# A change to a kernel

A Trainium2 kernel in raw Bass. Each change is traced through the code before it is run; then its result is given, and at the end why.

## The inputs

From the reference program:

~~~python
kernel_name = 'mk_gnn_preln_d4_gnn_r32_3507f9'
~~~

The reference program's inputs, by name, type and shape:

~~~text
x: float32 [3125, 256]
src: int32 [50000]
dst: int32 [50000]
edge_weight: float32 [50000]
edge_weight_n2: float32 [50000]
L0_gnn_W1: float32 [256, 512]
L0_gnn_b1: float32 [512]
L0_gnn_g1: float32 [512]
L0_gnn_bt1: float32 [512]
L0_gnn_W2: float32 [512, 256]
L0_gnn_b2: float32 [256]
L0_gnn_g2: float32 [256]
L0_gnn_bt2: float32 [256]
L0_gnn_eps_gin: float32 []
L1_gnn_gamma: float32 [256]
L1_gnn_beta: float32 [256]
L1_gnn_W_in: float32 [256, 256]
L1_gnn_b_in: float32 [256]
L1_gnn_W_out: float32 [256, 256]
L1_gnn_b_out: float32 [256]
L1_gnn_W_x2i: float32 [512, 512]
L1_gnn_b_x2i: float32 [512]
L1_gnn_W_h2h: float32 [256, 512]
L2_gnn_eps: float32 [1]
L2_gnn_W1: float32 [256, 256]
L2_gnn_b1: float32 [256]
L2_gnn_g1: float32 [256]
L2_gnn_be1: float32 [256]
L2_gnn_W2: float32 [256, 256]
L2_gnn_b2: float32 [256]
L2_gnn_g2: float32 [256]
L2_gnn_be2: float32 [256]
L3_gnn_W1: float32 [512, 512]
L3_gnn_b1: float32 [512]
L3_gnn_W2: float32 [512, 256]
L3_gnn_b2: float32 [256]
~~~

## The kernel

This version passes the check below. Parts that the changes do not touch are left out, as marked.

~~~python
import concourse.bass as bass
from concourse import mybir
from contextlib import ExitStack
P = 128
N = 3125
D = 256
E = 50000
EP = 125
EC = E // EP
NB = -(-N // P)
LAST = N - (NB - 1) * P
NP = NB * P
SP_IT = 5
CH_IT = 2 * SP_IT
# ... lines 15 to 21 stand in the diff
NT = -(-N // W)
LN_EPS = 1e-5
# ... lines 24 to 26 left out
SPLIT = 5
# ... lines 28 to 32 left out
PARTS = FIELDS - 2
assert PIT * COLS == EC
# ... lines 35 to 40 stand in the diff
FOLD_AT = 8
TU = 3
GTILES = -(-UNITS // TU)
assert UNITS * UNIT == NP and 2 * UNITS < ITERS and 2 * UNIT <= 512 and TU * UNIT <= 512
def rows(t):
    return LAST if t == NB - 1 else P
def width(n):
    return min(W, N - n * W)
def cols(n):
    return slice(n * W, n * W + width(n))
def ended_by(n):
    return [t for t in range(NB) if (t * P + rows(t) - 1) // W == n]
def groups_by(n):
    return [g for g in range(NB // GROUP) if ((g + 1) * GROUP * P - 1) // (TU * UNIT) == n]
def units(n):
    return slice(n * TU, min((n + 1) * TU, UNITS))
def unit_cols(n):
# ... lines 58 to 70 stand in the diff
        def sb(name, shape, dt):
            return ctx.enter_context(nc.sbuf_tensor(name, shape, dt))
        def sem(name):
# ... lines 74 to 84 stand in the diff
        Tm = Hm[:, 0:NB * D].rearrange("p (t f) -> p t f", t=NB)
        g0 = NB * D
        rowsbuf = Hm[:, g0:g0 + CH_IT * D].rearrange("p (c f) -> p c f", c=CH_IT)
        w0 = g0 + CH_IT * D
        Win = Hm[:, w0:w0 + 512].rearrange("p (k n) -> p k n", k=2)
        Wout = Hm[:, w0 + 512:w0 + 1024].rearrange("p (k n) -> p k n", k=2)
# ... lines 91 to 97 stand in the diff
        W1c = Wm[:, 0:512].rearrange("p (k n) -> p k n", k=2)
# ... lines 99 to 114 stand in the diff
        lnr = sb("lnr", [P, NB], f32)
        lnb = sb("lnb", [P, NB], f32)
# ... lines 117 to 165 left out
        part = [acc[:, 3 * NP + k * 4 * CHUNKS:3 * NP + (k + 1) * 4 * CHUNKS].rearrange("p (c r) -> p c r", r=4)
# ... lines 167 to 169 left out
        TTu = [TTm[:, k * N:k * N + NP] for k in range(2)]
        WT = [Hm[:, q * 512:(q + 1) * 512].rearrange("p (m n) -> p m n", m=2) for q in range(2)]
# ... lines 172 to 188 stand in the diff
                        ("L1_gnn_b_in", 2), ("L1_gnn_b_out", 2), ("L1_gnn_b_x2i", 4),
                        ("L2_gnn_b1", 2), ("L2_gnn_g1", 2), ("L2_gnn_be1", 2), ("L2_gnn_b2", 2),
# ... lines 191 to 193 left out
        eps_col = {0: at, 2: at + 1}
        NVEC = len(VCOL) + 2
# ... lines 196 to 208 stand in the diff
        w_loaded = sems("w_loaded", 4)
        b1_loaded = sem("b1_loaded")
        consts = sem("consts")
        stages_begun = sem("stages_begun")
# ... lines 213 to 226 left out
        merged = sem("merged")
        rec_loaded = sem("rec_loaded")
        filled = sems("filled", 8)
        emptied = sems("emptied", 8)
# ... lines 231 to 233 left out
        normed = sem("normed")
# ... lines 235 to 240 left out
        landed = sems("landed", SP_IT)
        hot = sem("hot")
        summed = sem("summed")
        added = sem("added")
        sums_clear = sem("sums_clear")
        last_clear = sem("last_clear")
# ... lines 247 to 250 left out
        u_ready = sem("u_ready")
        deg_stored = sem("deg_stored")
        rdeg_ready = sem("rdeg_ready")
        deg_loaded = sem("deg_loaded")
        parked = sem("parked")
# ... lines 256 to 266 stand in the diff
        out_stored = sem("out_stored")
        fills = [0] * 8
        jobs = {}
        def plan(stage, count, banks=range(8)):
            banks = list(banks)
            jobs[stage] = []
            for k in range(count):
                b = banks[k % len(banks)]
                fills[b] += 1
                jobs[stage].append((b, fills[b]))
# ... lines 277 to 283 left out
        plan("down0", 2 * NT)
        plan("back0", NB)
# ... lines 286 to 291 stand in the diff
        plan("up2", 2 * NT)
        plan("down2", 2 * NT)
# ... lines 294 to 301 left out
        def wait_filled(eng, stage, k):
            b, c = jobs[stage][k]
            eng.wait_ge(filled[b], c)
            return ps[b]
        def wait_emptied(eng, stage, k):
            b, c = jobs[stage][k]
            eng.wait_ge(emptied[b], c)
        def bank(stage, k):
            return jobs[stage][k][0]
        def block_starts(eng, o, row, first, count):
            at = row * CH_IT + first
            return nc.values_load_multi_w_load_instructions(
                blk_tab[o][:, ds(at, count)], engines=[eng], min_val=0, max_val=(NB - 1) * P,
                skip_runtime_bounds_check_because="a count of blocks times their nodes")[1]
        def iterations(eng, n, body, first=0):
            with eng.Fori(n * ITERS + first, (n + 1) * ITERS - 1) as i:
                body(i, False)
            body((n + 1) * ITERS - 1, True)
        def ahead(i, j, d, last):
            if j + d < SP_IT:
                return i, j + d
# ... lines 323 to 329 stand in the diff
            def edge_view(name):
                return a[name].rearrange("(p c) -> p c", p=EP)
# ... lines 332 to 335 left out
            nfull = NB - 1
# ... lines 337 to 355 left out
            def store_table(layer):
# ... lines 357 to 362 left out
                sp.dma_start(table[nfull * P:N, :], Tm[0:LAST, nfull, :]).then_inc(tab_written, 16)
            store_table(0)
            for k in range(SPLIT):
                sp.wait_ge(sc_done[k], 16 * (EC // SPLIT))
                sp.dma_start(recs[1][:, :, :] if k == 0 else part[k - 1],
                             recs_dram[k].rearrange("(p c) r -> p c r", p=P)).then_inc(rec_loaded, 16)
# ... lines 369 to 384 stand in the diff
            weight(W1c, "L2_gnn_W1", w_loaded[2])
            weight(W2c, "L2_gnn_W2", w_loaded[2])
            weight(W2e, "L3_gnn_W2", w_loaded[3])
            store_table(2)
# ... lines 389 to 410 stand in the diff
                for t in range(gidx * GROUP, (gidx + 1) * GROUP):
                    wait_emptied(sp, "back3", t)
                t0, t1 = gidx * GROUP, (gidx + 1) * GROUP
                full = min(t1, nfull)
                sp.dma_start(out[t0 * P:full * P, :].rearrange("(t p) f -> p t f", p=P),
                             xt[:, t0:full, :]).then_inc(out_stored, 16)
            sp.dma_start(out[nfull * P:N, :], xt[0:LAST, nfull, :]).then_inc(out_stored, 16)
            sp.wait_ge(out_stored, 16 * (NB // GROUP + 1))
        @block.gpsimd
        def _(pool):
# ... lines 421 to 428 left out
            nc.gpsimd.memset(zero16, 0.0).then_inc(consts, 1)
            nc.gpsimd.iota(iota_hi, [[1, CHUNKS]], base=0, channel_multiplier=0,
                           allow_small_or_imprecise_dtypes=True).then_inc(consts, 1)
            nc.gpsimd.iota(iota_lo, [[1, P]], base=0, channel_multiplier=0,
                           allow_small_or_imprecise_dtypes=True).then_inc(consts, 1)
            pool.wait_ge(consts, 9)
            nc.gpsimd.affine_select(out=ident[:, :], in_=ident[:, :], compare_op=ALU.not_equal, fill=1.0, base=0,
# ... lines 436 to 442 stand in the diff
                    pool.wait_ge(sc_staged[q], i + 1)
                    pool.sem_inc(stages_begun, 1)
                    for k in range(SC):
                        s = q * SC + k
                        if not isinstance(i, int) or s >= SPLIT:
                            pool.wait_ge(sc_done[k % SPLIT], 16 * (2 * q + k // SPLIT) + i * (32 * SC // SPLIT))
                            pool.sem_inc(stages_begun, 1)
# ... lines 450 to 453 left out
            def gather_pair(i, j, src, dst):
                pool.wait_ge(staged, i * SP_IT + j + 1)
                pool.sem_inc(stages_begun, 1)
                for c in (2 * j, 2 * j + 1):
                    pool.indirect_dma_start(
                        out=dst[:, c, :], out_offset=None, in_=src,
                        in_offset=bass.IndirectOffsetOnAxis(ap=stg_idx[:, c:c + 1], axis=0)
                    ).then_inc(landed[j], 16)
            def gathers(n, src, dst, first=0):
                with pool.Fori(n * ITERS + first, (n + 1) * ITERS) as i:
                    for j in range(SP_IT):
                        gather_pair(i, j, src, dst)
# ... lines 466 to 469 left out
            def all_filled(st):
                b, c = jobs[st][-1]
                pool.wait_ge(filled[b], c)
# ... lines 473 to 495 left out
            table_ready(2)
# ... lines 497 to 512 stand in the diff
                uses = 2 * SC // SPLIT
# ... lines 514 to 518 left out
                nc.scalar.copy(sst_rec[:, q * SC:(q + 1) * SC, :], erec[:, ds(c0, SC), :]).then_inc(sc_staged[q], 1)
# ... lines 520 to 557 left out
            def stage_pair(i, n, j):
                act.wait_ge(summed, i * CH_IT + 2 * j + 2)
                c0 = (i - n * ITERS) * CH_IT + 2 * j
                o = PASSES[n][0]
                nc.scalar.copy(stg_lw[:, 2 * j:2 * j + 2, :], recs[o][:, ds(c0, 2), 1:4])
                nc.scalar.copy(stg_idx[:, 2 * j:2 * j + 2], recs[o][:, ds(c0, 2), 0]).then_inc(staged, 1)
# ... lines 564 to 571 left out
            def take_products(st, bias, dst, nf):
                for n in range(NT):
                    for f in range(nf):
                        src = wait_filled(act, st, n * nf + f)
                        nc.scalar.activation(dst[:, f, cols(n)], src[:, 0:width(n)], ACT.Identity, bias=v(bias, f),
                                             scale=1.0).then_inc(emptied[bank(st, n * nf + f)], 1)
            def bn_deviation(k, nf):
                act.wait_ge(bn_var, k)
                nc.scalar.activation(bA[:, 0:nf], bmv[:, 0:nf, 1], ACT.Sqrt, bias=epst[:, 0:1],
                                     scale=1.0).then_inc(bn_std, 1)
                act.wait_ge(bn_ready, k)
            def scale_tiles(dst, nf, func):
                for n in range(NT):
# ... lines 585 to 591 stand in the diff
            stage_half(0, 1)
# ... lines 593 to 596 left out
            act.wait_ge(zero_filled, 16 * SPLIT)
# ... lines 598 to 636 left out
            last.then_inc(emptied[bank("turn1", 2)], 1)
            for q in range(2):
                with act.Fori(ITERS + FOLD_AT + 1 + q, ITERS + FOLD_AT + 2 + q) as i:
                    stage_iteration(i, 1)
                for k in range(2):
                    src = wait_filled(act, "fold1", 3 * q + k)
                    nc.scalar.activation(fold[q][:, k, :], src[:, :], ACT.Copy,
# ... lines 644 to 651 stand in the diff
                src = ps[5 + half][:, 0:2 * UNIT].rearrange("p (f n) -> p f n", f=2)
# ... lines 653 to 656 left out
                nc.scalar.copy(dst, src).then_inc(gates_kept, 1)
# ... lines 658 to 687 left out
            def take_q(t):
                src = wait_filled(act, "q3", t)
                if t >= QS:
                    act.wait_ge(q_stored[t % QS], 16 * (t // QS))
                nc.scalar.copy(qst[0:rows(t), t % QS, :], src[0:rows(t), :]).then_inc(emptied[bank("q3", t)], 1)
            for g in range(len(TG) + 1):
                if g < len(TG):
                    take_transpose(3, g)
# ... lines 696 to 735 stand in the diff
            def link(ins):
                nstep[0] += 1
                ins.then_inc(vstep, 1)
                dve.wait_ge(vstep, nstep[0])
# ... lines 740 to 838 left out
            def add_back(st, t):
                r = rows(t)
                src = wait_filled(dve, st, t)
                V.tensor_tensor(xt[0:r, t, :], xt[0:r, t, :], src[0:r, 0:D], ALU.add).then_inc(
                    emptied[bank(st, t)], 1)
# ... lines 844 to 851 left out
            def make_hot(i, j, wcol):
                dve.wait_ge(staged, i * SP_IT + j + 1)
                for c in (2 * j, 2 * j + 1):
                    if wcol is None:
                        last = V.tensor_scalar(oh[:, c, :], iota1[:, :], stg_lw[:, c, 0:1], None, ALU.is_equal)
                    else:
                        last = V.tensor_scalar(oh[:, c, :], iota1[:, :], stg_lw[:, c, 0:1], stg_lw[:, c, wcol:wcol + 1],
                                               ALU.is_equal, ALU.mult)
                last.then_inc(hot, 1)
            def add_chunk(i, c, dst, block0, slots):
                dve.wait_ge(summed, i * CH_IT + c + 1 + CH_IT)
                dve.wait_ge(added, i * CH_IT + c + SB)
                at = dst[:, 0:slots, ds(block0, P)]
                src = sum_bank(c)[:, 0:slots * P].rearrange("p (k n) -> p k n", k=slots)
                V.tensor_tensor(at, at, src, ALU.add).then_inc(added, 1)
# ... lines 867 to 922 left out
            def take_order():
# ... lines 924 to 929 left out
                V.tensor_tensor(recs[0][:, :, 2], recs[0][:, :, 2], p[4], ALU.add).then_inc(rec0_ready, 1)
            dve.sem_inc(added, SB)
            dve.sem_inc(joined, 2)
# ... lines 933 to 938 stand in the diff
            sort(1)
# ... lines 940 to 954 left out
            dve.wait_ge(sums_clear, 1)
            for k in range(SPLIT):
# ... lines 957 to 966 stand in the diff
                for f in range(2):
                    k = n * 2 + f
                    src = wait_filled(dve, "down0", k)
                    V.scalar_tensor_tensor(U[:, f, cols(n)], src[:, 0:width(n)], v("L0_gnn_b2", f), TT[:, f, cols(n)],
                                           ALU.add, ALU.add).then_inc(emptied[bank("down0", k)], 1)
                if n >= 1:
                    stats_of_tile("down0", U, 2, n - 1)
            link(stats_of_tile("down0", U, 2, NT - 1))
# ... lines 975 to 980 stand in the diff
                    last = V.bn_stats(bst[:, f, n, :], TT[:, f, cols(n)])
# ... lines 982 to 1016 left out
            V.tensor_tensor(W1e[:, 0:2, :], W1e[:, 0:2, :], W1e[:, 2:4, :], ALU.subtract).then_inc(wdiff, 1)
            stats_of("up2", H, 2)
            bn_scale(4, 2, "L2_gnn_g1", "L2_gnn_be1")
            stats_of("down2", U, 2)
# ... lines 1021 to 1035 stand in the diff
                    if t >= PFS:
                        dve.wait_ge(p_ready, t - PFS + 1)
# ... lines 1038 to 1090 stand in the diff
            def take_bank(st, k):
                b, c = jobs[st][k]
                if c > 1:
                    pe.wait_ge(emptied[b], c - 1)
                return ps[b]
            def done(ins, st, k):
                ins.then_inc(filled[bank(st, k)], 1)
# ... lines 1098 to 1150 left out
            def sum_pass(n, first=0, end=ITERS):
                with pe.Fori(n * ITERS + first, n * ITERS + end) as i:
                    for j in range(SP_IT):
                        sum_pair(i, j)
# ... lines 1155 to 1167 left out
            def down(st, w, nk, a0):
                for n in range(NT):
# ... lines 1170 to 1176 stand in the diff
            chunk_table(1, 0)
            counts(0, 2)
# ... lines 1179 to 1221 left out
            for q in range(2):
# ... lines 1223 to 1225 left out
                for k in range(3):
                    dst = take_bank("fold1", 3 * q + k)
                    for m in range(2):
                        if k < 2:
                            last = mm(dst[:, :], WT[q][:, m, k * P:(k + 1) * P], Wx2i[:, 2 * q + m, :],
                                      start=(m == 0), stop=(m == 1))
                        else:
# ... lines 1233 to 1243 stand in the diff
                    if j == 0:
# ... lines 1245 to 1298 left out
            for t in range(NB):
                rows_product("p3", t, 0)
# ... lines 1301 to 1349 stand in the diff
                back("back3", u_ready, lambda n: GTILES + 2 * (n + 1), ended_by(n - 1))
# ... lines 1351 to 1374 left out
~~~

## The check

Each version is built for the chip and then run in the instruction-level simulator with its race detector on. The run must end, and the outputs must be finite and agree with the reference within bounds. A version can fail by a data race, a semaphore race, a deadlock, NaN or inf, wrong values, a read of memory that it has not written, or a refusal by the build. The simulator fills memory that was never written with NaN and refuses most reads of bytes that still belong to an earlier tile. The race detector takes semaphore waits and drains, with what follows from them, as order. Queue order serves between TensorE's matmuls and transposes, except in the row-tile case below; on another engine it does not order a compute instruction's write after an earlier compute instruction's read, whatever the distance. It also counts as data races, when nothing orders them, two engines on one PSUM bank and 32-partition quadrant, reads included; two matmuls from different row tiles of one tiling mode into one bank and quadrant; and two Pool instructions in which different Q7 cores both read or both write the same 16 partitions, the cores being counted from each operand's start partition. A wait on an engine's compute instruction covers its earlier compute instructions. Most reads of SBUF or PSUM bytes last written under another tensor's name are refused, padding included.

## Change 1, to the kernel above

~~~diff
--- before.py
+++ after.py
@@ -15,7 +15,7 @@
 ITERS = -(-(E + NB * (P - 1)) // (P * CH_IT))
 CHUNKS = ITERS * CH_IT
 SB = 5
-assert CH_IT % SB == 0 and EP * EC == E
+assert CH_IT % SB == 0 and EP * EC == E and CHUNKS % (2 * CH_IT) == 0 and CHUNKS % 4 == 0
 LEAD = 2
 HID = 512
 W = 448
@@ -35,6 +35,10 @@
 MID = N // 2
 Q_FIRST = 16
 PFS = 3
+MKS = 2
+BODY = 2 * CH_IT
+PAIRS = CHUNKS // 2
+Q4 = 4
 GROUP = 5
 UNIT = 160
 UNITS = NP // UNIT
@@ -58,13 +62,14 @@
     return slice(n * TU * UNIT, min((n + 1) * TU * UNIT, NP))
 def gnn_kernel(nc, a, out):
     f32, bf16, f16, i32 = mybir.dt.float32, mybir.dt.bfloat16, mybir.dt.float16, mybir.dt.int32
+    f32r = mybir.dt.float32r
     ALU, ACT, AX = mybir.AluOpType, mybir.ActivationFunctionType, mybir.AxisListType
     ds = bass.ds
     table = nc.dram_tensor("table", [N, D], f32).ap()
     qtable = nc.dram_tensor("qtable", [N, HID], f32).ap()
     xpark = nc.dram_tensor("xpark", [N, D], f32).ap()
     degrow = nc.dram_tensor("degrow", [1, N], f32).ap()
-    rdegrow = nc.dram_tensor("rdegrow", [1, N], f32).ap()
+    loc_dram = nc.dram_tensor("loc_dram", [CHUNKS, P], bf16).ap()
     recs_dram = [nc.dram_tensor(f"recs_{k}", [P * CHUNKS, 4], f32).ap() for k in range(SPLIT)]
     ctx = ExitStack()
     with ctx:
@@ -74,11 +79,17 @@
             return ctx.enter_context(nc.semaphore(name))
         def sems(name, n):
             return [sem(f"{name}{k}") for k in range(n)]
-        x = sb("x", [P, NB * D], f32)
+        with ExitStack() as early:
+            acc = early.enter_context(nc.sbuf_tensor("acc", [P, 2 * 3 * NP], f32))
+            x = early.enter_context(nc.sbuf_tensor("x", [P, NB * D], f32))
+            rec1 = early.enter_context(nc.sbuf_tensor("rec1", [P, CHUNKS, 4], f32))
+        PT = sb("PT", [P, NB, 2, HID], f32r)
+        ohT = sb("ohT", [P, CH_IT, P], f32r)
+        rec1_rest = sb("rec1_rest", [P, 4 * CHUNKS - CH_IT * P], f32)
+        PTf = PT[:, :, :, :].rearrange("p b r f -> p (b r f)")
         xt = x[:, :].rearrange("p (t f) -> p t f", t=NB)
         TTm = sb("TT", [P, N + NP], f32)
         TT = TTm[:, 0:2 * N].rearrange("p (k n) -> p k n", k=2)
-        acc = sb("acc", [P, 2 * 3 * NP], f32)
         sums = [acc[:, o * 3 * NP:(o + 1) * 3 * NP].rearrange("p (k n) -> p k n", k=3) for o in range(2)]
         Hm = sb("H", [P, 4 * NP + 260], f32)
         H = Hm[:, 0:4 * NP].rearrange("p (k n) -> p k n", k=4)
@@ -91,7 +102,7 @@
         Wx2i = Hm[:, w0 + 1024:w0 + 3072].rearrange("p (k n) -> p k n", k=4)
         Wh2h = Hm[:, w0 + 3072:w0 + 4096].rearrange("p (k n) -> p k n", k=2)
         W1e = Hm[:, w0:w0 + 2048].rearrange("p (k n) -> p k n", k=4)
-        recs = [sb(f"rec{o}", [P, CHUNKS, 4], f32) for o in range(2)]
+        recs = [sb("rec0", [P, CHUNKS, 4], f32), rec1]
         Wm = sb("Wm", [P, 2048], f32)
         W1a = Wm[:, 0:1024].rearrange("p (k n) -> p k n", k=2)
         W2a = Wm[:, 1024:2048].rearrange("p (k n) -> p k n", k=4)
@@ -99,16 +110,22 @@
         W2c = Wm[:, 512:1024].rearrange("p (k n) -> p k n", k=2)
         W2e = Wm[:, 1024:2048].rearrange("p (k n) -> p k n", k=4)
         b1bc = Wm[:, 0:HID]
+        b2bc = Wm[:, HID:HID + D]
         oh = sb("oh", [P, CH_IT, P], f32)
         iota1 = sb("iota1", [P, P], f32)
         ident = sb("ident", [P, P], f32)
         identb = sb("identb", [P, P], bf16)
         ones = sb("ones", [P, P], f32)
         stg_idx = sb("stg_idx", [P, CH_IT], i32)
+        stg_row = sb("stg_row", [P, BODY], i32)
+        stg_loc = sb("stg_loc", [P, BODY], f32)
+        node_col = sb("node_col", [P, 1], f32)
         stg_lw = sb("stg_lw", [P, CH_IT, 3], f32)
         blk_tabs = sb("blk_tabs", [64, CHUNKS], i32)
         blk_tab = [blk_tabs[32 * o:32 * o + 1, :] for o in range(2)]
-        rdeg_sq = sb("rdeg_sq", [EP, N // EP], f32)
+        deg_col = sb("deg_col", [P, NB], f32)
+        rdeg_col = sb("rdeg_col", [P, NB], f32)
+        full_col = sb("full_col", [P, NB], f32)
         vec = sb("vec", [P, 48], f32)
         lnst = sb("lnst", [P, 2 * GROUP, 6], f32)
         lnmv = sb("lnmv", [P, NB, 2], f32)
@@ -172,17 +189,16 @@
         fold = [Wm[:, q * 1024:(q + 1) * 1024].rearrange("p (k n) -> p k n", k=2) for q in range(2)]
         fold_row = [w[0:1, :, :].rearrange("p k n -> p (k n)") for w in (Win, Wout)]
         U = sums[0]
-        PT = acc[:, 0:NB * 3 * HID // 2].bitcast(bf16).rearrange("p (b r f) -> p b r f", b=NB, r=3)
-        PTf = acc[:, 0:NB * 3 * HID // 2].bitcast(bf16)
-        hbuf = x[:, 0:CH_IT * HID].rearrange("p (c f) -> p c f", c=CH_IT)
-        pf = [recs[1][:, :, :].rearrange("p c r -> p (c r)")[:, q * HID:(q + 1) * HID] for q in range(PFS)]
+        hbuf = TTm[:, 0:CH_IT * HID].rearrange("p (c f) -> p c f", c=CH_IT)
+        row_of = CH_IT * P // 2
+        loc_row = [m[:, at:at + row_of].bitcast(bf16) for m, at in ((TTm, CH_IT * HID), (Wm, 0))]
+        assert CH_IT * HID + row_of <= N + NP
+        pf = [rec1[:, :, :].rearrange("p c r -> p (c r)")[:, q * HID:(q + 1) * HID] for q in range(PFS)]
+        top = [oh[:, :, :].rearrange("p c n -> p (c n)")[:, q * HID:(q + 1) * HID] for q in range(MKS)]
         qst = rowsbuf.rearrange("p c f -> p (c f)").rearrange("p (q f) -> p q f", f=HID)
         QS = 5
-        ohb = oh[:, :, :].rearrange("p c n -> p (c n)").bitcast(bf16).rearrange("p (c n h) -> p c n h", n=P, h=2)
-        ohT = recs[1][:, :, :].rearrange("p c r -> p (c r)")[:, 0:CH_IT * P // 2].bitcast(bf16).rearrange(
-            "p (c n) -> p c n", n=P)
-        deg = TT[:, 0, :]
-        rdeg = TT[:, 1, :]
+        LQ = CHUNKS // Q4
+        locs = Hm[0:LQ, 0:CHUNKS * P // LQ // 2].bitcast(bf16).rearrange("p (q n) -> p q n", q=Q4)
         VCOL, at = {}, 0
         for name, n in (("L0_gnn_b1", 4), ("L0_gnn_g1", 4), ("L0_gnn_bt1", 4), ("L0_gnn_b2", 2),
                         ("L0_gnn_g2", 2), ("L0_gnn_bt2", 2), ("L1_gnn_gamma", 2), ("L1_gnn_beta", 2),
@@ -196,13 +212,17 @@
         def v(name, k=None):
             o, n = VCOL[name]
             return vec[:, o:o + n] if k is None else vec[:, o + k:o + k + 1]
-        ps = [ctx.enter_context(nc.psum_tensor(f"ps{b}", [P, 512], f32)) for b in range(8)]
-        flip_bank = ps[SB + 2][:, 0:P].bitcast(bf16).rearrange("p (c n) -> p c n", n=P)
-        def spread_bank(c):
-            return ps[SB + c % 2][:, :]
+        psum = ctx.enter_context(nc.psum_tensor("psum", [P, 8 * 512], f32))
+        ps = [psum[:, b * 512:(b + 1) * 512] for b in range(8)]
+        def spread_banks(g):
+            return psum[:, (4 + 2 * (g % 2)) * 512:(6 + 2 * (g % 2)) * 512].rearrange("p (c f) -> p c f", c=2)
+        def hidden_bank(c):
+            return ps[c % 4]
+        def over_x(t):
+            return (t + 1) * 2 * HID > 2 * 3 * NP
         def sum_bank(c):
             return ps[c % SB][:, :]
-        CONSTS = 12
+        CONSTS = 13
         edges_loaded = sem("edges_loaded")
         x_loaded = sem("x_loaded")
         vec_loaded = sem("vec_loaded")
@@ -256,11 +276,19 @@
         unparked = sem("unparked")
         q_stored = sems("q_stored", QS)
         wdiff = sem("wdiff")
-        p_sum = sem("p_sum")
+        p_made = sem("p_made")
+        p_top = sem("p_top")
         p_hi = sem("p_hi")
         p_ready = sem("p_ready")
-        flipped = sem("flipped")
-        flip_copied = sem("flip_copied")
+        x_full = sem("x_full")
+        locs_ready = sem("locs_ready")
+        locs_stored = sem("locs_stored")
+        row_loaded = sems("row_loaded", 2)
+        staged4 = sem("staged4")
+        turned = sem("turned")
+        rose = sem("rose")
+        near = sem("near")
+        hot4 = sem("hot4")
         spread = sem("spread")
         joined = sem("joined")
         relued = sem("relued")
@@ -286,6 +314,7 @@
         plan("T1", 2 * len(TG))
         plan("turn1", 3, (5, 6, 7))
         plan("fold1", 6, (5, 6, 7))
+        plan("locs1", 1, (5,))
         plan("gates1", 4 * GTILES, range(4))
         plan("back1", NB, range(4, 8))
         plan("T2", 2 * len(TG))
@@ -323,7 +352,7 @@
             return None if last else (i + 1, j + d - SP_IT)
         PASSES = [(0, None, 0), (0, 1, 0), (1, 2, 1), (1, 1, 0), (0, None, 0)]
         ORDER = ["count1", "table1", "count0", "table0", "T0", "up0", "down0", "back0", "T1", "turn1", "fold1",
-                 "gates1", "back1", "T2", "up2", "down2", "back2", "T3", "q3", "p3", "down3", "back3"]
+                 "locs1", "gates1", "back1", "T2", "up2", "down2", "back2", "T3", "q3", "p3", "down3", "back3"]
         block = ctx.enter_context(nc.Block())
         @block.sync
         def _(sp):
@@ -369,16 +398,20 @@
             sp.wait_ge(added, CHUNKS + SB)
             sp.dma_start(degrow, sums[0][0:1, 2, 0:N]).then_inc(deg_stored, 16)
             sp.wait_ge(deg_stored, 16)
-            sp.dma_start(rdeg_sq[:, :], degrow.rearrange("o (p c) -> (o p) c", p=EP)).then_inc(deg_loaded, 16)
+            with nc.allow_non_contiguous_dma(reason="a degree for each partition"):
+                sp.dma_start(deg_col[:, 0:nfull], degrow[:, 0:nfull * P].rearrange("o (t p) -> p (o t)", p=P)).then_inc(
+                    deg_loaded, 16)
+                sp.dma_start(deg_col[0:LAST, nfull:NB], degrow[:, nfull * P:N].rearrange("o n -> n o")).then_inc(
+                    deg_loaded, 16)
             b, c = jobs["down0"][-1]
             sp.wait_ge(filled[b], c)
             weight(Win, "L1_gnn_W_in", w_loaded[1])
             weight(Wout, "L1_gnn_W_out", w_loaded[1])
             weight(Wx2i, "L1_gnn_W_x2i", w_loaded[1])
             weight(Wh2h, "L1_gnn_W_h2h", w_loaded[1])
-            sp.wait_ge(rdeg_ready, 2)
-            sp.dma_start(rdegrow.rearrange("o (p c) -> (o p) c", p=EP), rdeg_sq[:, :]).then_inc(deg_stored, 16)
             store_table(1)
+            sp.wait_ge(locs_ready, 1)
+            sp.dma_start(loc_dram.rearrange("(q p) n -> p q n", q=Q4), locs).then_inc(locs_stored, 16)
             for k in range(1, 5):
                 b, c = jobs["gates1"][-k]
                 sp.wait_ge(filled[b], c)
@@ -389,22 +422,30 @@
             weight(W1e, "L3_gnn_W1", w_loaded[3])
             b, c = jobs["down2"][-1]
             sp.wait_ge(filled[b], c)
-            sp.dma_start(b1bc, a["L3_gnn_b1"].rearrange("(o n) -> o n", o=1).to_broadcast([P, HID])).then_inc(
-                b1_loaded, 16)
-            sp.wait_ge(normed, 4 * NB)
+            for dst, name, n in ((b1bc, "L3_gnn_b1", HID), (b2bc, "L3_gnn_b2", D)):
+                sp.dma_start(dst, a[name].rearrange("(o n) -> o n", o=1).to_broadcast([P, n])).then_inc(b1_loaded, 16)
+            for t in range(NB):
+                wait_emptied(sp, "q3", t)
+                sp.dma_start(qtable[t * P:t * P + rows(t), :], qst[0:rows(t), t % QS, :]).then_inc(q_stored[t % QS], 16)
+            sp.wait_ge(x_full, NB)
             main, tail = tiles(xpark)
             sp.dma_start(main, xt[:, 0:nfull, :]).then_inc(parked, 16)
             sp.dma_start(tail, xt[0:LAST, nfull, :]).then_inc(parked, 16)
-            for t in range(NB):
-                wait_emptied(sp, "q3", t)
-                sp.dma_start(qtable[t * P:t * P + rows(t), :], qst[0:rows(t), t % QS, :]).then_inc(q_stored[t % QS], 16)
             b, c = jobs["p3"][-1]
             sp.wait_ge(filled[b], c)
-            sp.wait_ge(deg_stored, 32)
-            sp.dma_start(deg, degrow.to_broadcast([P, N])).then_inc(deg_loaded, 16)
-            sp.dma_start(rdeg, rdegrow.to_broadcast([P, N])).then_inc(deg_loaded, 16)
+            sp.wait_ge(locs_stored, 16)
+            def load_row(i, q):
+                sp.dma_start(loc_row[q], loc_dram[ds(i * CH_IT, CH_IT), :].rearrange("c n -> (c n)").rearrange(
+                    "(o n) -> o n", o=1).to_broadcast([P, CH_IT * P])).then_inc(row_loaded[q], 16)
+            load_row(0, 0)
+            sp.wait_ge(p_ready, NB)
+            load_row(1, 1)
+            with sp.Fori(1, ITERS // 2) as i:
+                for q in range(2):
+                    sp.wait_ge(rose, i * CH_IT + q * SP_IT - SP_IT)
+                    load_row(i * 2 + q, q)
             sp.wait_ge(parked, 32)
-            sp.wait_ge(summed, 5 * CHUNKS + CH_IT)
+            sp.wait_ge(spread, PAIRS + 2)
             sp.dma_start(xt[:, 0:nfull, :], main).then_inc(unparked, 16)
             sp.dma_start(xt[0:LAST, nfull, :], tail).then_inc(unparked, 16)
             for gidx in range(NB // GROUP):
@@ -436,7 +477,9 @@
                                     pattern=[[-1, P]], channel_multiplier=1).then_inc(consts, 1)
             nc.gpsimd.affine_select(out=tri, in_=tri, compare_op=ALU.is_gt, fill=0.0, base=0,
                                     pattern=[[1, EP]], channel_multiplier=-1).then_inc(consts, 1)
-            pool.wait_ge(consts, CONSTS - 1)
+            pool.wait_ge(consts, CONSTS - 2)
+            nc.gpsimd.iota(node_col[:, :], [[0, 1]], base=-1, channel_multiplier=-1,
+                           allow_small_or_imprecise_dtypes=True).then_inc(consts, 1)
             nc.gpsimd.tensor_copy(identb[:, :], ident[:, :]).then_inc(consts, 1)
             def scatter_stage(i):
                 for q in range(2):
@@ -497,16 +540,24 @@
             gathers(3, table, rowsbuf)
             all_filled("T3")
             nc.gpsimd.memset(Hm[:, 0:NB * D], 0.0).then_inc(sums_clear, 1)
-            pool.wait_ge(parked, 32)
+            all_filled("p3")
+            nc.gpsimd.memset(Hm[:, NB * D:4 * NP], 0.0).then_inc(sums_clear, 1)
             for q in range(QS):
                 pool.wait_ge(q_stored[q], 16 * (NB // QS))
-            for j in range(4):
-                gather_pair(4 * ITERS, j, qtable, hbuf)
-            all_filled("p3")
-            nc.gpsimd.memset(Hm[:, NB * D:4 * NP], 0.0).then_inc(sums_clear, 1)
-            for j in range(4, SP_IT):
-                gather_pair(4 * ITERS, j, qtable, hbuf)
-            gathers(4, qtable, hbuf, 1)
+            def gather_hidden(i, q):
+                pool.wait_ge(staged4, i + 1)
+                pool.sem_inc(stages_begun, 1)
+                for j in range(SP_IT):
+                    pool.wait_ge(summed, i * CH_IT + (4 * CHUNKS + 2 * j + 2))
+                    pool.sem_inc(stages_begun, 1)
+                    for c in (2 * j, 2 * j + 1):
+                        pool.indirect_dma_start(
+                            out=hbuf[:, c, :], out_offset=None, in_=qtable,
+                            in_offset=bass.IndirectOffsetOnAxis(ap=stg_row[:, q * CH_IT + c:q * CH_IT + c + 1], axis=0)
+                        ).then_inc(landed[j], 16)
+            with pool.Fori(0, ITERS // 2) as i:
+                for q in range(2):
+                    gather_hidden(i * 2 + q, q)
         @block.scalar
         def _(act):
             def stage_half(i, q):
@@ -585,7 +636,6 @@
                     for f in range(nf):
                         nc.scalar.activation(dst[:, f, cols(n)], dst[:, f, cols(n)], func, bias=bC[:, f:f + 1],
                                              scale=bA[:, f:f + 1]).then_inc(act_ready, 1)
-            act.sem_inc(flip_copied, 1)
             act.sem_inc(gates_kept, 1)
             act.wait_ge(order_ready, 1)
             stage_half(0, 0)
@@ -644,8 +694,13 @@
                                          scale=bA[:, k:k + 1]).then_inc(emptied[bank("fold1", 3 * q + k)], 1)
                 src = wait_filled(act, "fold1", 3 * q + 2)
                 nc.scalar.copy(fold_row[q], src[0:1, :]).then_inc(emptied[bank("fold1", 3 * q + 2)], 1)
+            src = wait_filled(act, "locs1", 0)
+            nc.scalar.copy(locs.rearrange("p q n -> p (q n)"), src[0:LQ, :]).then_inc(emptied[bank("locs1", 0)], 1)
+            act.wait_ge(emptied[bank("locs1", 0)], jobs["locs1"][0][1])
+            act.sem_inc(locs_ready, 1)
             with act.Fori(ITERS + FOLD_AT + 3, 2 * ITERS) as i:
                 stage_iteration(i, 1)
+            act.wait_ge(locs_stored, 16)
             act.wait_ge(merged, SPLIT - 1)
             def keep_gates(u, half):
                 act.wait_ge(gates_begun, 2 * u + half + 1)
@@ -696,40 +751,75 @@
                 for t in blocks_of(g - 1):
                     if t < Q_FIRST:
                         take_q(t)
-            for j in range(4):
-                stage_pair(4 * ITERS, 4, j)
-            def p_part(t, part3):
-                nc.scalar.copy(PT[0:rows(t), t, part3, :], pf[t % PFS][0:rows(t), :]).then_inc(p_hi, 1)
-            for t in range(NB + 1):
-                if t < NB:
-                    wait_emptied(act, "p3", t)
-                    if t == NB - 1:
-                        act.wait_ge(last_clear, 1)
-                    p_part(t, 0)
-                if t >= 1:
-                    act.wait_ge(p_sum, t)
-                    p_part(t - 1, 1)
+            def stage_rows(i, q):
+                sl = slice(q * CH_IT, (q + 1) * CH_IT)
+                nc.scalar.activation(stg_loc[:, sl], recs[0][:, ds(i * CH_IT, CH_IT), 1], ACT.Copy, scale=-1.0)
+                nc.scalar.copy(stg_row[:, sl], recs[0][:, ds(i * CH_IT, CH_IT), 0]).then_inc(staged4, 1)
+            stage_rows(0, 0)
+            stage_rows(1, 1)
+            def p_part(t):
+                act.wait_ge(p_top, t + 1)
+                if over_x(t):
+                    act.wait_ge(parked, 32)
+                if t == NB - 1:
+                    act.wait_ge(last_clear, 1)
+                nc.scalar.copy(PT[0:rows(t), t, 0, :], top[t % MKS][0:rows(t), :]).then_inc(p_hi, 1)
+            for t in range(NB):
+                p_part(t)
                 if Q_FIRST + t < NB:
                     take_q(Q_FIRST + t)
-            def flips(i, j):
-                l = i - 4 * ITERS
-                act.wait_ge(flipped, l * SP_IT + j + 1)
-                act.wait_ge(spread, l * CH_IT + 2 * j + 2)
-                nc.scalar.copy(ohT[:, 2 * j:2 * j + 2, :], flip_bank).then_inc(flip_copied, 1)
-            def relus(i, j):
+            def turn(I, g):
+                q, j = g // SP_IT, g % SP_IT
+                act.wait_ge(row_loaded[q], I * 16 + 16)
+                if not isinstance(I, int) or I * CH_IT + g >= SP_IT:
+                    act.wait_ge(spread, I * CH_IT + g - 2)
+                t = ohT[:, 2 * j:2 * j + 2, :].rearrange("p c n -> p (c n)")
+                nc.scalar.activation(t, loc_row[q][:, 2 * j * P:(2 * j + 2) * P], ACT.Abs, bias=node_col[:, 0:1],
+                                     scale=1.0).then_inc(rose, 1)
+                act.wait_ge(rose, I * CH_IT + g + 1)
+                nc.scalar.activation(t, t.bitcast(f32), ACT.Relu, bias=ones[:, 0:1], scale=-1.0).then_inc(turned, 1)
+            def hot(I, g):
+                j = g % SP_IT
+                act.wait_ge(summed, I * BODY + (4 * CHUNKS + 2 * g + 2))
                 for c in (2 * j, 2 * j + 1):
-                    act.wait_ge(joined, (i - 4 * ITERS) * CH_IT + c + 3)
-                    nc.scalar.activation(hbuf[:, c, :], hbuf[:, c, :], ACT.Relu).then_inc(relued, 1)
+                    col = g // SP_IT * CH_IT + c
+                    last = nc.scalar.activation(oh[:, c, :], iota1[:, :], ACT.Abs, bias=stg_loc[:, col:col + 1], scale=1.0)
+                last.then_inc(near, 1)
+                act.wait_ge(near, I * CH_IT + g + 1)
+                t = oh[:, 2 * j:2 * j + 2, :]
+                nc.scalar.activation(t, t, ACT.Relu, bias=ones[:, 0:1], scale=-1.0).then_inc(hot4, 1)
+            def relu(I, g):
+                j = g % SP_IT
+                act.wait_ge(joined, I * CH_IT + g + 3)
+                t = hbuf[:, 2 * j:2 * j + 2, :]
+                nc.scalar.activation(t, t, ACT.Relu).then_inc(relued, 1)
             act.wait_ge(p_ready, NB)
-            flips(4 * ITERS, 0)
-            flips(4 * ITERS, 1)
-            relus(4 * ITERS, 0)
-            def body4(i, last):
-                for j in range(SP_IT):
-                    for d, do in ((4, lambda i, j: stage_pair(i, 4, j)), (2, flips), (1, relus)):
-                        if (nxt := ahead(i, j, d, last)) is not None:
-                            do(*nxt)
-            iterations(act, 4, body4)
+            for g in range(3):
+                turn(0, g)
+            hot(0, 0)
+            hot(0, 1)
+            relu(0, 0)
+            def body4(I, last):
+                for g in range(CH_IT):
+                    for d, do in ((1, relu), (3, turn), (2, hot)):
+                        if g + d < CH_IT:
+                            do(I, g + d)
+                        elif not last:
+                            do(I + 1, g + d - CH_IT)
+                    if not last and g == SP_IT:
+                        stage_rows(I * 2 + 2, 0)
+                if not last:
+                    stage_rows(I * 2 + 3, 1)
+            with act.Fori(0, ITERS // 2 - 1) as I:
+                body4(I, False)
+            body4(ITERS // 2 - 1, True)
+            for n in range(NT):
+                for f in range(2):
+                    src = wait_filled(act, "down3", 2 * n + f)
+                    b, c = jobs["down3"][2 * n + f]
+                    nc.scalar.copy(U[:, f, cols(n)], src[:, 0:width(n)]).then_inc(emptied[b], 1)
+                    act.wait_ge(emptied[b], c)
+                    act.sem_inc(u_ready, 1)
         @block.vector
         def _(dve):
             nstep = [0]
@@ -933,6 +1023,7 @@
             dve.sem_inc(made, 1)
             V.memset(epst[:, :], LN_EPS)
             V.memset(TTm[:, 2 * N:N + NP], 0.0)
+            V.memset(deg_col[:, :], 1.0)
             link(V.memset(lnmv[:, :, :], 1.0))
             dve.wait_ge(edges_loaded, 64)
             dve.wait_ge(consts, CONSTS)
@@ -957,10 +1048,6 @@
                 dve.wait_ge(sc_done[k], 16 * (EC // SPLIT))
             sum_pass(0)
             gin_input(eps_col[0])
-            dve.wait_ge(deg_loaded, 16)
-            V.tensor_scalar(rdeg_sq[:, :], rdeg_sq[:, :], 1e-8, None, ALU.add).then_inc(rdeg_ready, 1)
-            dve.wait_ge(rdeg_ready, 1)
-            V.reciprocal(rdeg_sq[:, :], rdeg_sq[:, :]).then_inc(rdeg_ready, 1)
             stats_of("up0", H, 4)
             bn_scale(1, 4, "L0_gnn_g1", "L0_gnn_bt1")
             for n in range(NT):
@@ -975,6 +1062,10 @@
             bn_scale(2, 2, "L0_gnn_g2", "L0_gnn_bt2")
             layer_norm(1, "back0")
             take_transposes(1)
+            dve.wait_ge(deg_loaded, 32)
+            link(V.tensor_scalar(rdeg_col[:, :], deg_col[:, :], 1e-8, None, ALU.add))
+            link(V.reciprocal(rdeg_col[:, :], rdeg_col[:, :]))
+            V.tensor_tensor(full_col[:, :], deg_col[:, :], rdeg_col[:, :], ALU.mult).then_inc(rdeg_ready, 1)
             dve.wait_ge(sums_clear, 3)
             def node_stats(f):
                 for n in range(NT):
@@ -1021,15 +1112,18 @@
             bn_scale(5, 2, "L2_gnn_g2", "L2_gnn_be2")
             layer_norm(3, "back2")
             take_transposes(3)
-            V.memset(PT[:, NB - 1, :, :].rearrange("p r f -> p (r f)"), 0.0).then_inc(last_clear, 1)
-            dve.wait_ge(b1_loaded, 16)
-            def hots(i, j):
-                make_hot(i, j, None)
-            hots(4 * ITERS, 0)
-            hots(4 * ITERS, 1)
-            def p_written(t, part3):
-                return max(1, 2 * t) if part3 == 0 else min(2 * t + 3, 2 * NB)
+            dve.wait_ge(b1_loaded, 32)
+            dve.wait_ge(rdeg_ready, 1)
+            dve.wait_ge(normed, 4 * NB)
+            for t in range(NB):
+                r = rows(t)
+                V.scalar_tensor_tensor(xt[0:r, t, :], b2bc[0:r, :], full_col[0:r, t:t + 1], xt[0:r, t, :], ALU.mult,
+                                       ALU.add).then_inc(x_full, 1)
+            dve.wait_ge(merged, SPLIT - 1)
             for t in range(NB + 2):
+                if t == NB - 2:
+                    dve.wait_ge(parked, 32)
+                    V.memset(PT[:, NB - 1, :, :].rearrange("p r f -> p (r f)").bitcast(f32), 0.0).then_inc(last_clear, 1)
                 if t < NB:
                     r = rows(t)
                     src = wait_filled(dve, "p3", t)
@@ -1038,53 +1132,60 @@
                     V.tensor_tensor(pf[t % PFS][0:r, :], src[0:r, :], b1bc[0:r, :],
                                     ALU.add).then_inc(emptied[bank("p3", t)], 1)
                 if 1 <= t <= NB:
-                    r, p = rows(t - 1), pf[(t - 1) % PFS]
-                    dve.wait_ge(p_hi, p_written(t - 1, 0))
-                    V.tensor_tensor(p[0:r, :], p[0:r, :], PT[0:r, t - 1, 0, :], ALU.subtract).then_inc(p_sum, 1)
+                    u = t - 1
+                    r = rows(u)
+                    wait_emptied(dve, "p3", u)
+                    if u >= MKS:
+                        dve.wait_ge(p_hi, u - MKS + 1)
+                        dve.wait_ge(p_ready, u - MKS + 1)
+                    V.tensor_scalar(top[u % MKS][0:r, :].bitcast(i32), pf[u % PFS][0:r, :].bitcast(i32), -4096, None,
+                                    ALU.bitwise_and).then_inc(p_top, 1)
                 if t >= 2:
-                    r, p = rows(t - 2), pf[(t - 2) % PFS]
-                    dve.wait_ge(p_hi, p_written(t - 2, 1))
-                    V.tensor_tensor(PT[0:r, t - 2, 2, :], p[0:r, :], PT[0:r, t - 2, 1, :],
+                    u = t - 2
+                    r = rows(u)
+                    dve.wait_ge(p_top, u + 1)
+                    if over_x(u):
+                        dve.wait_ge(parked, 32)
+                    if u == NB - 1:
+                        dve.wait_ge(last_clear, 1)
+                    V.tensor_tensor(PT[0:r, u, 1, :], pf[u % PFS][0:r, :], top[u % MKS][0:r, :],
                                     ALU.subtract).then_inc(p_ready, 1)
-            dve.wait_ge(last_clear, 1)
             dve.wait_ge(sums_clear, 6)
-            def join(i, j):
-                dve.wait_ge(landed[j], 32 * i + 32)
-                for c in (2 * j, 2 * j + 1):
-                    dve.wait_ge(spread, (i - 4 * ITERS) * CH_IT + c + 1 + CH_IT)
-                    V.tensor_tensor(hbuf[:, c, :], hbuf[:, c, :], spread_bank(c), ALU.add).then_inc(joined, 1)
-            def add_hidden(i, j, start):
-                for c in (2 * j, 2 * j + 1):
-                    add_chunk(i, c, H, start[c], 4)
-            join(4 * ITERS, 0)
-            def body4(i, last):
-                first = block_starts(mybir.EngineType.DVE, 0, i - 4 * ITERS, 0, CH_IT)
-                for j in range(SP_IT):
-                    if (nxt := ahead(i, j, 2, last)) is not None:
-                        hots(*nxt)
-                    if j >= 1:
-                        add_hidden(i, j - 1, first)
-                    if (nxt := ahead(i, j, 1, last)) is not None:
-                        join(*nxt)
-                add_hidden(i, SP_IT - 1, first)
-            iterations(dve, 4, body4)
+            def join(I, g):
+                j = g % SP_IT
+                dve.wait_ge(landed[j], I * 64 + (32 * 4 * ITERS + 32 * (g // SP_IT) + 32))
+                dve.wait_ge(spread, I * CH_IT + g + 3)
+                t = hbuf[:, 2 * j:2 * j + 2, :]
+                V.tensor_tensor(t, t, spread_banks(g), ALU.add).then_inc(joined, 1)
+            def add_hidden(I, g, blocks):
+                for c in (2 * g, 2 * g + 1):
+                    dve.wait_ge(summed, I * BODY + (4 * CHUNKS + CH_IT + c + 1))
+                    dve.wait_ge(added, I * BODY + (4 * CHUNKS + c + SB))
+                    at = H[:, :, ds(blocks[c], P)]
+                    V.tensor_tensor(at, at, hidden_bank(c).rearrange("p (k n) -> p k n", k=4), ALU.add).then_inc(added, 1)
+            join(0, 0)
+            def body4(I, last):
+                blocks = block_starts(mybir.EngineType.DVE, 0, I * 2, 0, BODY)
+                for g in range(CH_IT):
+                    if g >= 1:
+                        add_hidden(I, g - 1, blocks)
+                    if g + 1 < CH_IT:
+                        join(I, g + 1)
+                    elif not last:
+                        join(I + 1, 0)
+                add_hidden(I, CH_IT - 1, blocks)
+            with dve.Fori(0, ITERS // 2 - 1) as I:
+                body4(I, False)
+            body4(ITERS // 2 - 1, True)
             dve.wait_ge(added, 5 * CHUNKS + SB)
-            dve.wait_ge(deg_loaded, 48)
-            for n in range(NT):
-                for f in range(2):
-                    k = n * 2 + f
-                    src = wait_filled(dve, "down3", k)
-                    b, c = jobs["down3"][k]
-                    V.scalar_tensor_tensor(U[:, f, cols(n)], deg[:, cols(n)], v("L3_gnn_b2", f), src[:, 0:width(n)],
-                                           ALU.mult, ALU.add).then_inc(emptied[b], 1)
-                    dve.wait_ge(emptied[b], c)
-                    V.tensor_tensor(U[:, f, cols(n)], U[:, f, cols(n)], rdeg[:, cols(n)], ALU.mult).then_inc(u_ready, 1)
-                if n == 1:
-                    dve.wait_ge(unparked, 32)
-                for t in ended_by(n - 1):
-                    add_back("back3", t)
-            for t in ended_by(NT - 1):
-                add_back("back3", t)
+            def finish_rows(t):
+                r = rows(t)
+                src = wait_filled(dve, "back3", t)
+                V.scalar_tensor_tensor(xt[0:r, t, :], src[0:r, 0:D], rdeg_col[0:r, t:t + 1], xt[0:r, t, :], ALU.mult,
+                                       ALU.add).then_inc(emptied[bank("back3", t)], 1)
+            dve.wait_ge(unparked, 32)
+            for t in range(NB):
+                finish_rows(t)
         @block.tensor
         def _(pe):
             mm = nc.tensor.matmul
@@ -1170,7 +1271,7 @@
                     pe.wait_ge(act_ready, a0 + nk * (n + 1))
                     products(st, n, 2, [(w[:, k, :], H[:, k, cols(n)]) for k in range(nk)], n * 2)
             pe.sem_inc(summed, CH_IT)
-            pe.sem_inc(spread, CH_IT)
+            pe.sem_inc(spread, 2)
             pe.sem_inc(used, RING)
             pe.wait_ge(consts, CONSTS)
             counts(1, 1)
@@ -1233,11 +1334,19 @@
                             last = mm(dst[0:1, :], ccol[:, 2 * q + m:2 * q + m + 1], Wx2i[:, 2 * q + m, :],
                                       start=(m == 0), stop=(m == 1))
                     done(last, "fold1", 3 * q + k)
-            sum_pass(1, FOLD_AT + 2, ITERS)
+            sum_pass(1, FOLD_AT + 2, FOLD_AT + 3)
+            for k in range(3):
+                wait_emptied(pe, "fold1", 3 + k)
+            dst = take_bank("locs1", 0)
+            for q in range(Q4):
+                last = nc.tensor.transpose(dst[0:LQ, q * P:(q + 1) * P], recs[0][:, q * LQ:(q + 1) * LQ, 1], ident[:, :])
+            done(last, "locs1", 0)
+            sum_pass(1, FOLD_AT + 3, ITERS)
             pass_end(1)
             pe.wait_ge(act_ready, 8 * NT)
             for k in range(6):
                 wait_emptied(pe, "fold1", k)
+            wait_emptied(pe, "locs1", 0)
             with pe.Fori(0, UNITS) as u:
                 for half, j in ((h, j) for h in range(2) for j in range(SP_IT)):
                     sum_pair(u * 2 + (2 * ITERS + half), j)
@@ -1301,49 +1410,41 @@
                 if Q_FIRST + t < NB:
                     rows_product("q3", Q_FIRST + t, 2)
             drained("down3")
-            def flip(i, j):
-                l = i - 4 * ITERS
-                pe.wait_ge(hot, i * SP_IT + j + 1)
-                pe.wait_ge(flip_copied, l * SP_IT + j + 1)
-                for c in range(2):
-                    last = nc.tensor.transpose(flip_bank[:, c, :], ohb[:, 2 * j + c, :, 1], identb[:, :])
-                last.then_inc(flipped, 1)
-            def spread_pair(i, j, starts):
-                l = i - 4 * ITERS
-                pe.wait_ge(flip_copied, l * SP_IT + j + 2)
-                for c in (2 * j, 2 * j + 1):
-                    pe.wait_ge(joined, l * CH_IT + c + 1)
-                    for part3 in range(3):
-                        last = mm(spread_bank(c), ohT[:, c, :],
-                                  PTf[:, ds(starts[c % 2] * (3 * HID // P) + part3 * HID, HID)], start=(part3 == 0),
-                                  stop=(part3 == 2))
-                    last.then_inc(spread, 1)
-            def sum_hidden(i, j):
-                l = i - 4 * ITERS
-                pe.wait_ge(relued, l * CH_IT + 2 * j + 2)
-                for c in (2 * j, 2 * j + 1):
-                    pe.wait_ge(added, i * CH_IT + c + 1)
+            def spread_pair(I, g, blocks):
+                j = g % SP_IT
+                pe.wait_ge(turned, I * CH_IT + g + 1)
+                pe.wait_ge(joined, I * CH_IT + g + 1)
+                dst = spread_banks(g)
+                for k in range(2):
+                    for part in range(2):
+                        last = mm(dst[:, k, :], ohT[:, 2 * j + k, :], PTf[:, ds(blocks[k] * (2 * HID // P) + part * HID, HID)],
+                                  start=(part == 0), stop=(part == 1))
+                last.then_inc(spread, 1)
+            def sum_hidden(I, g):
+                j = g % SP_IT
+                pe.wait_ge(hot4, I * CH_IT + g + 1)
+                pe.wait_ge(relued, I * CH_IT + g + 1)
+                for c in (2 * g, 2 * g + 1):
+                    pe.wait_ge(added, I * BODY + (4 * CHUNKS + SB - 4 + c + 1))
                     for k in range(4):
-                        last = mm(sum_bank(c)[:, k * P:(k + 1) * P], hbuf[:, c, k * P:(k + 1) * P], oh[:, c, :],
-                                  start=True, stop=True)
+                        last = mm(hidden_bank(c)[:, k * P:(k + 1) * P], hbuf[:, c % CH_IT, k * P:(k + 1) * P],
+                                  oh[:, c % CH_IT, :], start=True, stop=True)
                     last.then_inc(summed, 1)
             PEE = mybir.EngineType.PE
-            flip(4 * ITERS, 0)
             pe.wait_ge(p_ready, NB)
-            flip(4 * ITERS, 1)
-            spread_pair(4 * ITERS, 0, block_starts(PEE, 0, 0, 0, 2))
-            def body4(i, last):
-                l = i - 4 * ITERS
-                first = block_starts(PEE, 0, l, 2, CH_IT - 2)
-                if not last:
-                    first = (*first, *block_starts(PEE, 0, l + 1, 0, 2))
-                for j in range(SP_IT):
-                    if (nxt := ahead(i, j, 1, last)) is not None:
-                        spread_pair(*nxt, first[2 * j:2 * j + 2])
-                    if (nxt := ahead(i, j, 2, last)) is not None:
-                        flip(*nxt)
-                    sum_hidden(i, j)
-            iterations(pe, 4, body4)
+            pe.wait_ge(p_hi, NB)
+            spread_pair(0, 0, block_starts(PEE, 0, 0, 0, 2))
+            def body4(I, last):
+                blocks = block_starts(PEE, 0, I * 2, 2, BODY - 2 if last else BODY)
+                for g in range(CH_IT):
+                    if g + 1 < CH_IT:
+                        spread_pair(I, g + 1, blocks[2 * g:2 * g + 2])
+                    elif not last:
+                        spread_pair(I + 1, 0, blocks[2 * g:2 * g + 2])
+                    sum_hidden(I, g)
+            with pe.Fori(0, ITERS // 2 - 1) as I:
+                body4(I, False)
+            body4(ITERS // 2 - 1, True)
             pe.wait_ge(added, 5 * CHUNKS + SB)
             for n in range(NT):
                 products("down3", n, 2, [(W2e[:, k, :], H[:, k, cols(n)]) for k in range(4)], n * 2)
~~~

### Trace

1. Hunks in diff order.
- Asserts added on CHUNKS; constants MKS, BODY, PAIRS, Q4; `rdegrow` dropped; `loc_dram` added.
- `acc`, `x`, `rec1` are allocated and released; `PT`, `ohT`, `rec1_rest` lie over them.
- `b2bc`, `stg_row`, `stg_loc`, `node_col`, `deg_col`, `rdeg_col`, `full_col` are new. `hbuf` moves to TTm, `loc_row` to TTm and Wm; `top` lies in oh, `locs` in Hm.
- One `psum` tensor; spread banks 4-7, hidden banks 0-3; CONSTS 13; new semaphores and plan "locs1".
- Sync: degree columns, locs store, b2 load, q3 stores before parking, row loads, reload on spread.
- Pool: `node_col` iota; second memset moved; gathers rewritten.
- Scalar: locs copy, rows, `p_part`, turn, hot, relu, U copies.
- Vector: degree columns, x_full, top and rest split, join, add, finish.
- Tensor: locs transposes, spread, sum.

2. Numbers. 53175/1280 rounds up, so ITERS = 42, CHUNKS = 420, BODY = 20, LQ = 105, PAIRS = 210. 420 % 20 = 0 and 420 % 4 = 0. The asserts hold.

3. Overlay. acc is 76800 B, x 25600, rec1 6720. PT is 25*2*512*4 = 102400 = acc + x; ohT 5120 plus rec1_rest 1600 = 6720. Block t ends at column (t+1)*1024 against 19200, so `over_x` starts at t = 18. SBUF growth outside the overlay is about 364 B; lines 117 to 165 are left out, so no total can be formed.

4. consts. Pool waits 11, then iota and copy bring 13 = CONSTS. node_col is -1-p, and |loc-1-p| is zero at p = loc-1, which fits 1-based positions (name `iota1`). Values up to 128 are exact in bf16. Closed as far as printed.

5. locs. Four transposes of [128,105] fill ps[5][0:105, 0:512] in 128-column steps; ACT copies, waits on emptied, then raises `locs_ready`; SP stores, and ACT waits `locs_stored` 16. PE waits the emptied fold jobs 3-5 first. Closed.

6. row loads. SP loop i = 1..20 waits rose >= 10i+5q-5. At i=1,q=0 that is 5, the five turns of half 0. At i=20,q=1 it is 200, the turns before I=20. ACT waits row_loaded[q] >= 16(I+1). loc_row[1] lies over b1bc and b2bc; SP waits p_ready 25 first, which covers the Vector reads of both. Closed.

7. turn. Slot reuse at pair G needs pair G-5 spread: 2+(G-4) = G-2, the value waited. Pair 5 waits 3; pair 209 waits 207. The in-place Relu waits rose = G+1. pf bytes under ohT are covered by `act.wait_ge(p_ready, NB)`. Closed.

8. spread and join. PE pair G waits joined G+1, with join initially 2, so pair G-2 on the same two banks is read. DVE waits spread G+3 = 2+G+1. Each matmul stays in one bank. Closed.

9. Sums. Summed starts at 10. add_hidden waits 1680+10+c+1, correct. PE waits added 1680+5-4+c+1 = 1680+5+(c-3), so chunk c-4 on bank c%4 is added. Gathers wait 1680+10i+2j+2, the previous user of the two hbuf slots; for i=1,j=0, 1692, two chunks of pass 4. landed base 32*168 plus 64I+32(g//5)+32 matches. Closed.

10. Parking. Does ACT deadlock at p_part(18) on parked? SP first stores all q3 tiles; ACT takes tile 24 at t = 8, long before 18; x_full precedes the p3 loop on Vector. SP then parks. No cycle.

11. Mask and halves. -4096 on i32 keeps the upper 20 bits; part 1 is the remainder. How the builder encodes the integer immediate is not shown. Block 24 is memset after parked, and both writers wait `last_clear`. PE waits p_ready and p_hi. Closed on the visible lines.

12. Finish. x gains b2*deg*rdeg before parking; finish_rows adds src*rdeg. deg_loaded reaches 32 before rdeg_col is made. xt is reloaded after spread 212 = PAIRS+2. U is rewritten under acc before `back3` reads it, with u_ready raised only after emptied is observed. Closed.

13. Pool memset. New order:
`all_filled("p3")`
`nc.gpsimd.memset(Hm[:, NB * D:4 * NP], 0.0).then_inc(sums_clear, 1)`
`for q in range(QS): pool.wait_ge(q_stored[q], 16 * (NB // QS))`.
The memset covers columns 6400 to 12800. `rowsbuf` starts at g0 = 6400 and has 2560 columns, and `qst` is its view: slots 0-4 at 6400 to 8960. Formerly the q_stored waits stood before this memset. Does something else order the last qst stores before it?

14. Readers of qst are SP's `sp.dma_start(qtable[...], qst[0:rows(t), t % QS, :])`. ACT's take_q(t) waits `q_stored[t % QS]` at 16*(t//5): for t = 24 that is 64, store 19. Stores 20 to 24 bring each semaphore to 80, and before the memset no printed line awaits 80. SP does not wait on q_stored either; it goes on to x_full and parking.

15. What does filled p3 imply? PE's 25th p3 product needs a bank emptied by the Vector add of an earlier p3 tile, and the q3 banks emptied by ACT's copies. ACT's emptied increment precedes the store. Through Vector, parked enters only at u = 18, at t = 20 and after that trip's add; with four or more p3 banks it does not reach the last fill. The p3 plan line is left out. Even where parked did reach it, parked counts other transfers: the Trainium skill's DMA page states that completion is not FIFO per issuing engine. By that wording parking may prove nothing about store 24.

16. So the Pool write to Hm columns 6400 to 8960 and the DMA reads of slots for tiles 20 to 24 have no order. In time the stores would likely be finished, since q3 ends near t = 8 of the p3 loop, so values may be right; the detector judges by semaphores. The other half of the range, W1e at 8960 and up, is closed by p3 filled and by q3 preceding it on the PE.

17. Weighing. The unordered pair in steps 13 to 16 exists on every schedule. Build risks (f32r operands, SBUF space, the `(o t)` grouping on a sliced row) are possible but unproved. The forecast is that the detector would report a race between the memset and the qst stores.

Verdict before the run: it fails with a data race (chance of passing: 10 in 100).

### Result

The version passed the check. It also gave the right result on a Trainium2 chip.

## Why change 1 passed

A near version failed with a data race:

~~~text
RaceCondition: Single-core race (core 0)
READ(x) without proper synchronization with prior op WRITE(PT) which is DVE instruction #5765, but this READ is only synchronized with DVE instructions through #5764.
Prior Instruction I-6178 : DVE Memset wait:S[emptied7]>=35 out=[dt.float32@PT_set+24576:[[25600, 128], [1, 1024]]] mode=Const constant=0  update:S[last_clear]++1
[cut]
~~~

From that version to this one (the hunks that bear on the fault; 3 others are left out):

~~~diff
--- before.py
+++ after.py
@@ -219,4 +219,6 @@
         def hidden_bank(c):
             return ps[c % 4]
+        def over_x(t):
+            return (t + 1) * 2 * HID > 2 * 3 * NP
         def sum_bank(c):
             return ps[c % SB][:, :]
@@ -756,6 +760,9 @@
             def p_part(t):
                 act.wait_ge(p_top, t + 1)
+                if over_x(t):
+                    act.wait_ge(parked, 32)
+                if t == NB - 1:
+                    act.wait_ge(last_clear, 1)
                 nc.scalar.copy(PT[0:rows(t), t, 0, :], top[t % MKS][0:rows(t), :]).then_inc(p_hi, 1)
-            act.wait_ge(last_clear, 1)
             for t in range(NB):
                 p_part(t)
@@ -1105,5 +1113,4 @@
             layer_norm(3, "back2")
             take_transposes(3)
-            V.memset(PT[:, NB - 1, :, :].rearrange("p r f -> p (r f)").bitcast(f32), 0.0).then_inc(last_clear, 1)
             dve.wait_ge(b1_loaded, 32)
             dve.wait_ge(rdeg_ready, 1)
@@ -1115,4 +1122,7 @@
             dve.wait_ge(merged, SPLIT - 1)
             for t in range(NB + 2):
+                if t == NB - 2:
+                    dve.wait_ge(parked, 32)
+                    V.memset(PT[:, NB - 1, :, :].rearrange("p r f -> p (r f)").bitcast(f32), 0.0).then_inc(last_clear, 1)
                 if t < NB:
                     r = rows(t)
@@ -1135,6 +1145,8 @@
                     r = rows(u)
                     dve.wait_ge(p_top, u + 1)
-                    if u * 2 * HID + 2 * HID > 2 * 3 * NP:
+                    if over_x(u):
                         dve.wait_ge(parked, 32)
+                    if u == NB - 1:
+                        dve.wait_ge(last_clear, 1)
                     V.tensor_tensor(PT[0:r, u, 1, :], pf[u % PFS][0:r, :], top[u % MKS][0:r, :],
                                     ALU.subtract).then_inc(p_ready, 1)
~~~

The riskiest place is the overlay of `PT` on `acc` and `x`. Block 24 of `PT` is columns 24576 to 25600. `x` starts at column 19200, so that block covers `x` columns 5376 to 6400, which are tiles 21 to 24.

The near version ran `V.memset(PT[:, NB - 1, ...])` before the `x_full` loop, which still reads and rewrites those tiles, and before the parking DMA copied them out. The message names that memset (offset 24576, 1024 columns) as the prior write and a READ(x) not synchronised with it. The reader is cut off; likely it is the loop's `V.scalar_tensor_tensor(xt[0:r, t, :], ...)`. Apart from the race, that memset would have zeroed live `x` data; no value comparison was shown.

This version issues the memset at `if t == NB - 2:` after `dve.wait_ge(parked, 32)`. SP parks only after `sp.wait_ge(x_full, NB)`, so the loop's reads of `x` and the copy-out precede the memset. Scalar and Vector writes of `PT` from block 18 wait `parked` through `over_x`, and both writers of block 24 also wait `last_clear`. The rule is the stated check: semaphore waits and drains count as order. The message reports a read after the memset's write without such an order; the moved memset now also has a semaphore order after the earlier reads. The order itself comes from the code.

The trace in hindsight. The forecast rested on steps 13 to 17. The overlap is real: `qst` lies in Hm columns 6400 to 8960, and the memset stands before the `q_stored` waits.

Step 16 said "have no order", and step 17 "on every schedule", although step 15 had noted that the p3 bank plan decides whether `parked` reaches the last p3 fill. With three or fewer cycled banks it does: tile 24 then needs tile 21 emptied, which follows the Vector wait on `parked`. Even that leaves open whether the checker counts `parked` as covering earlier stores on SP's queue. The pass shows no report on this pair; which order served is not shown. A certain race was therefore not established by the printed lines.

Step 11 closed the block-24 memset correctly but briefly, and step 3 gave the columns without working out that they cover `x` tiles 21 to 24. That arithmetic, with `x_full` before `parked`, shows the main risk closed.

To carry over. When a new tensor is laid over one still in use, convert each block to the old tensor's columns and check that every write, clears included, waits for the last read or copy-out. Call a race certain only if each possible waiting chain has been excluded by printed lines.
